# A change to a kernel

A Trainium2 kernel in Tile for eight cores. Each change is traced through the code before it is run; then its result is given, and at the end why.

## The inputs

From the reference program:

~~~python
kernel_name = 'mk_adaln_d1_jaxref_r4_50fd78'
~~~

The reference program's inputs, by name, type and shape, before any split over the cores:

~~~text
L0_attn_x: bfloat16 [8, 1024, 256]
L0_attn_W_q: bfloat16 [256, 256]
L0_attn_W_k: bfloat16 [256, 256]
L0_attn_W_v: bfloat16 [256, 256]
L0_attn_W_o: bfloat16 [256, 256]
L0_attn_W_down_kv: bfloat16 [256, 64]
L0_attn_W_up_k: bfloat16 [64, 256]
L0_attn_W_up_v: bfloat16 [64, 256]
L0_ffn_w_gate: bfloat16 [704, 256]
L0_ffn_w_up: bfloat16 [704, 256]
L0_ffn_w_down: bfloat16 [256, 704]
L0_c: bfloat16 [8, 256]
L0_wmod: bfloat16 [256, 1536]
~~~

## The kernel

This version passes the check below. Lines that stand in the diff are not repeated here, as marked.

~~~python
import numpy as np
from concourse import mybir, bass
F = mybir.dt.float32
B = mybir.dt.bfloat16
R = mybir.dt.float32r
I32 = mybir.dt.int32
AF = mybir.ActivationFunctionType
AX = mybir.AxisListType
OP = mybir.AluOpType
PSUM = bass.MemoryType.PSUM
DRAM = bass.MemoryType.DRAM
S, D, H, HD, DL, INNER = 1024, 256, 16, 16, 64, 704
NT = 8
WIN = 2
NEG = -3.0e38
# ... lines 16 to 24 stand in the diff
    t = np.arange(S)
    Erow = np.exp(0.01 * (t - 511.5)).astype(np.float32)
    d = np.arange(128)
    di, dj = d[:, None], d[None, :]
    Dpp = np.where(di >= dj, 1.0, np.exp(-0.02 * (dj - di))).astype(np.float32)
# ... lines 30 to 38 stand in the diff
        tc.tile_pool(name="pm", bufs=1, space=PSUM) as pm,
# ... lines 40 to 77 stand in the diff
        V.scalar_tensor_tensor(out=sc[:], in0=th[:], scalar=1.0, in1=c[:], op0=OP.add, op1=OP.mult)
        V.tensor_scalar(out=sc[:], in0=sc[:], scalar1=0.5, scalar2=None, op0=OP.mult)
# ... lines 80 to 87 stand in the diff
                T.matmul(pmod[:, j], lhsT=wmod[:, k, j * 128:(j + 1) * 128], rhs=schl[:, k], start=k == 0, stop=k == 1)
# ... lines 89 to 119 stand in the diff
                for i, nme in enumerate(("W_k", "W_v")):
# ... lines 121 to 222 stand in the diff
            V.tensor_scalar(out=scl[:], in0=bm[:], scalar1=float(np.float32(1 / 6)), scalar2=floor, op0=OP.mult, op1=OP.max)
            inv = pool.tile([P, nb], F, name="inv" + tag)
# ... lines 225 to 291 stand in the diff
            pn = ps_misc([16, 128], B)
            T.transpose(pn[:], nm[:], ident[:])
            nmT = wk.tile([16, 128], B, name="nmT")
# ... lines 295 to 365 stand in the diff
                T.transpose(ph[0:w_, i], hq[:, i * 128:i * 128 + w_], ident[:])
            hqT = wk.tile([128, 6, 128], B, name="hqT")
# ... lines 368 to 391 stand in the diff
~~~

## The check

Each version is built for the chip and then run in the instruction-level simulator with its race detector on. The run must end, and the outputs must be finite and agree with the reference within bounds. A version can fail by a data race, a semaphore race, a deadlock, NaN or inf, wrong values, a read of memory that it has not written, or a refusal by the build. The simulator fills memory that was never written with NaN and refuses most reads of bytes that still belong to an earlier tile. Tile gives a tile its slot at its first write; tiles of one tag take their slots in the order in which the code first writes them, while other ready work may be reordered; a deadlock over slots is found when the kernel is built.

## Change 1, to the kernel above

~~~diff
--- before.py
+++ after.py
@@ -16,9 +16,8 @@
 MAGIC = float(1.5 * 2 ** 22)
 def input_shard_spec():
     ax = ("core_a", "core_b", "hbm")
-    return {"L0_attn_x": (ax, None, None), "L0_c": (ax, None)}
-def head(hp):
-    return 2 * (hp % 8) + hp // 8
+    return {"L0_attn_x": (ax, None, None), "L0_c": (ax, None), "L0_ffn_w_gate": (ax, None),
+            "L0_ffn_w_up": (ax, None), "L0_ffn_w_down": (ax, None)}
 def kernel(tc, ins, outs):
     nc = tc.nc
     V, A, G, T, SY = nc.vector, nc.scalar, nc.gpsimd, nc.tensor, nc.sync
@@ -30,9 +29,9 @@
     tabE = nc.inline_tensor(np.stack([1.0 / Erow, Erow]).astype(np.float32).reshape(1, 2, S))
     tabD = nc.inline_tensor(Dpp)
     tabI = nc.inline_tensor(np.eye(128, dtype=np.float32))
+    group = [list(range(8))]
     with (
         tc.tile_pool(name="cst", bufs=1) as cst,
-        tc.tile_pool(name="dr", bufs=1, space=DRAM) as dr,
         tc.tile_pool(name="p1", bufs=2, space=PSUM) as p1,
         tc.tile_pool(name="p2", bufs=2, space=PSUM) as p2,
         tc.tile_pool(name="pav", bufs=1, space=PSUM) as pav,
@@ -40,38 +39,72 @@
     ):
         st_cm = tc.tile_pool(name="st", bufs=1)
         st = st_cm.__enter__()
-        wk = st
         def ps_misc(shape, dt=F):
             return pm.tile(shape, dt, name="misc", tag="misc")
         x = cst.tile([128, NT, D], B, name="x")
-        SY.dma_start(out=x[:], in_=ins["L0_attn_x"][0].rearrange("(t p) d -> p t d", p=128))
+        xin = ins["L0_attn_x"][0].rearrange("(t p) d -> p t d", p=128)
+        SY.dma_start(out=x[:, 0:4], in_=xin[:, 0:4])
+        A.dma_start(out=x[:, 4:8], in_=xin[:, 4:8])
         c = st.tile([128, 2], B, name="c")
-        A.dma_start(out=c[:], in_=ins["L0_c"][0].rearrange("(k p) -> p k", p=128))
+        SY.dma_start(out=c[:], in_=ins["L0_c"][0].rearrange("(k p) -> p k", p=128))
         wmod = st.tile([128, 2, 6 * D], B, name="wmod")
         SY.dma_start(out=wmod[:], in_=ins["L0_wmod"].rearrange("(k p) n -> p k n", p=128))
+        identf = cst.tile([128, 128], F, name="identf")
+        G.dma_start(out=identf[:], in_=tabI[:])
         w4 = {}
-        for i, nme in enumerate(("W_k", "W_v", "W_q", "W_o")):
+        for nme in ("W_k", "W_v", "W_q", "W_o"):
             w = st.tile([128, 2, D], B, name=nme)
-            (A if i < 2 else SY).dma_start(out=w[:], in_=ins["L0_attn_" + nme].rearrange("(k p) n -> p k n", p=128))
+            A.dma_start(out=w[:], in_=ins["L0_attn_" + nme].rearrange("(k p) n -> p k n", p=128))
             w4[nme] = w
         wdn = st.tile([128, 2, DL], B, name="wdn")
-        A.dma_start(out=wdn[:], in_=ins["L0_attn_W_down_kv"].rearrange("(k p) n -> p k n", p=128))
-        wup = st.tile([64, 2, D], B, name="wup")
-        A.dma_start(out=wup[:, 0], in_=ins["L0_attn_W_up_k"][:, :])
-        A.dma_start(out=wup[:, 1], in_=ins["L0_attn_W_up_v"][:, :])
-        identf = cst.tile([128, 128], F, name="identf")
-        G.dma_start(out=identf[:], in_=tabI[:])
-        ident = cst.tile([128, 128], B, name="ident")
-        V.tensor_copy(ident[:], identf[:])
+        SY.dma_start(out=wdn[:], in_=ins["L0_attn_W_down_kv"].rearrange("(k p) n -> p k n", p=128))
+        wup = st.tile([128, 2, D], B, name="wup")
+        for i in range(2):
+            SY.dma_start(out=wup[64 * i:64 * i + 64, 0], in_=ins["L0_attn_W_up_k"][:, :])
+            SY.dma_start(out=wup[64 * i:64 * i + 64, 1], in_=ins["L0_attn_W_up_v"][:, :])
         Dm = cst.tile([128, 128], F, name="Dm")
         G.dma_start(out=Dm[:], in_=tabD[:])
         EE = st.tile([128, 2, S], F, name="EE")
         G.dma_start(out=EE[:], in_=tabE[:].broadcast_to([128, 2, S]))
-        wg = st.tile([88, 2, 8, D], B, name="wg")
-        G.dma_start(out=wg[:, 0], in_=ins["L0_ffn_w_gate"].rearrange("(r p) k -> p r k", p=88))
-        G.dma_start(out=wg[:, 1], in_=ins["L0_ffn_w_up"].rearrange("(r p) k -> p r k", p=88))
-        wd = st.tile([128, 2, INNER], B, name="wd")
-        G.dma_start(out=wd[:], in_=ins["L0_ffn_w_down"].rearrange("(r p) k -> p r k", p=128))
+        wg = st.tile([88, 2, D], B, name="wg")
+        G.dma_start(out=wg[:, 0], in_=ins["L0_ffn_w_gate"][:, :])
+        G.dma_start(out=wg[:, 1], in_=ins["L0_ffn_w_up"][:, :])
+        wd = st.tile([32, INNER], B, name="wd")
+        G.dma_start(out=wd[:], in_=ins["L0_ffn_w_down"][:, :])
+        ident = cst.tile([128, 128], B, name="ident")
+        V.tensor_copy(ident[:], identf[:])
+        halfs = cst.tile([128, NT], F, name="halfs")
+        V.memset(halfs[:], -0.5)
+        QK = [cst.tile([128, 8, S], B, name=f"QK{v}") for v in range(4)]
+        KL, KU, QL, QU = QK
+        KZ = cst.tile([128, 128], B, name="KZ")
+        onesr = st.tile([1, S], B, name="onesr")
+        V.memset(onesr[:], 1.0)
+        V.memset(KZ[:], 0.0)
+        for p in range(2):
+            SY.dma_start(out=KZ[64 * p + 48:64 * p + 49, :], in_=onesr[0:1, 0:128])
+            for v in range(2):
+                SY.dma_start(out=QK[v][64 * p + 48:64 * p + 49], in_=onesr[:].unsqueeze(1).broadcast_to([1, 8, S]))
+        def ln_stats(pool, src, n, tag):
+            sx = pool.tile([128, n, 6], F, name="sx" + tag)
+            mv = pool.tile([128, n, 2], F, name="mv" + tag)
+            for i in range(n):
+                V.bn_stats(out=sx[:, i], in_=src[:, i])
+                V.bn_aggr(out=mv[:, i], in_=sx[:, i])
+            ve = pool.tile([128, n], F, name="ve" + tag)
+            V.tensor_scalar(out=ve[:], in0=mv[:, :, 1], scalar1=1e-5, scalar2=None, op0=OP.add)
+            rs = pool.tile([128, n], F, name="rs" + tag)
+            G.tensor_tensor(out=rs[:], in0=ve[:], in1=halfs[:, 0:n], op=OP.pow)
+            return mv, rs
+        phs = [p2.tile([128, S], F, name="s2", tag="s2") for _ in range(2)]
+        for g in range(2):
+            mv, rs = ln_stats(st, x[:, 4 * g:4 * g + 4], 4, f"a{g}")
+            for i in range(4):
+                tt = 4 * g + i
+                xn = st.tile([128, D], F, name=f"xn{tt % 4}")
+                V.tensor_scalar(out=xn[:], in0=x[:, tt], scalar1=mv[:, i, 0:1], scalar2=rs[:, i:i + 1], op0=OP.subtract, op1=OP.mult)
+                for k in range(2):
+                    T.transpose(phs[k][:, tt * 128:(tt + 1) * 128], xn[:, k * 128:(k + 1) * 128], identf[:])
         th = st.tile([128, 2], F, name="th")
         A.activation(th[:], c[:], AF.Tanh, scale=0.5)
         sc = st.tile([128, 2], F, name="sc")
@@ -80,8 +113,6 @@
         schl = st.tile([128, 2, 2], B, name="schl")
         V.tensor_copy(schl[:, :, 0], sc[:])
         V.tensor_tensor(out=schl[:, :, 1], in0=sc[:], in1=schl[:, :, 0], op=OP.subtract)
-        scb = st.tile([128, 2, 2, 128], B, name="scb")
-        V.tensor_copy(scb[:], schl[:].unsqueeze(3).broadcast_to([128, 2, 2, 128]))
         pmod = ps_misc([128, 4, 2])
         for j in range(4):
             for k in range(2):
@@ -89,31 +120,9 @@
         modT = st.tile([128, 4], F, name="modT")
         V.tensor_reduce(out=modT[:], in_=pmod[:], axis=AX.X, op=OP.add)
         V.tensor_scalar(out=modT[:, 2:4], in0=modT[:, 2:4], scalar1=1.0, scalar2=None, op0=OP.add)
-        modr = cst.tile([128, 4, D], F, name="modr")
-        pmr = p2.tile([128, 4, D], F, name="s2", tag="s2")
-        for n in range(2):
-            for k in range(2):
-                for hl in range(2):
-                    T.matmul(pmr[:, 2 * n:2 * n + 2], lhsT=scb[:, k, hl], rhs=wmod[:, k, 512 + 512 * n:1024 + 512 * n],
-                             start=k == 0 and hl == 0, stop=k == 1 and hl == 1)
-        V.tensor_copy(modr[:], pmr[:])
-        V.tensor_scalar(out=modr[:, 2], in0=modr[:, 2], scalar1=1.0, scalar2=None, op0=OP.add)
-        for g in (0, 3):
-            sg = wk.tile([128, D], F, name="sg")
-            V.tensor_scalar(out=sg[:], in0=modr[:, g], scalar1=0.0, scalar2=2.0, op0=OP.is_ge, op1=OP.mult)
-            ab = wk.tile([128, D], F, name="ab")
-            V.tensor_scalar(out=ab[:], in0=modr[:, g], scalar1=-1.0, scalar2=None, op0=OP.mult)
-            V.tensor_tensor(out=ab[:], in0=ab[:], in1=modr[:, g], op=OP.max)
-            V.tensor_scalar(out=ab[:], in0=ab[:], scalar1=0.25, scalar2=None, op0=OP.max)
-            V.scalar_tensor_tensor(out=modr[:, g], in0=sg[:], scalar=-1.0, in1=ab[:], op0=OP.add, op1=OP.mult)
-        ga, sb_, cb1, gb = (modr[:, i] for i in range(4))
-        wqf = st.tile([128, 2, D], F, name="wqf")
-        V.tensor_copy(wqf[:], w4["W_q"][:])
-        wdnf = st.tile([128, 2, DL], F, name="wdnf")
-        V.tensor_copy(wdnf[:], wdn[:])
-        wupf = st.tile([64, 2, D], F, name="wupf")
-        V.tensor_scalar(out=wupf[:, 0], in0=wup[:, 0], scalar1=0.0625, scalar2=None, op0=OP.mult)
-        V.tensor_copy(wupf[:, 1], wup[:, 1])
+        sahl = st.tile([128, 2, 2], B, name="sahl")
+        V.tensor_copy(sahl[:, :, 0], modT[:, 0:2])
+        V.tensor_tensor(out=sahl[:, :, 1], in0=modT[:, 0:2], in1=sahl[:, :, 0], op=OP.subtract)
         pat = p1.tile([128, 2, D], F, name="s1", tag="s1")
         for mt in range(2):
             for kt in range(2):
@@ -121,102 +130,112 @@
                     T.matmul(pat[:, mt, kt * 128:(kt + 1) * 128], lhsT=w4[nme][:, kt, mt * 128:(mt + 1) * 128], rhs=ident[:],
                              start=i == 0, stop=i == 1)
         AT = st.tile([128, 2, D], F, name="AT")
-        V.tensor_copy(AT[:], pat[:])
-        pb = ps_misc([128, 2, DL])
+        A.copy(AT[:], pat[:])
+        wdnf = st.tile([128, 2, DL], F, name="wdnf")
+        A.copy(wdnf[:], wdn[:])
+        pb = p1.tile([128, 2, DL], F, name="s1", tag="s1")
         for kt in range(2):
             for mt in range(2):
                 T.matmul(pb[:, kt], lhsT=AT[:, mt, kt * 128:(kt + 1) * 128], rhs=wdnf[:, mt], start=mt == 0, stop=mt == 1)
-        Bw = st.tile([128, 2, DL], F, name="Bw")
-        V.tensor_copy(Bw[:], pb[:])
-        wof = cst.tile([128, 2, D], F, name="wof")
-        wo_p = st.tile([128, 2, D], B, name="wo_p")
-        for hp in range(16):
-            h = head(hp)
-            r0 = (hp % 8) * 16
-            G.dma_start(out=wo_p[r0:r0 + 16, hp // 8], in_=ins["L0_attn_W_o"][h * 16:h * 16 + 16, :])
-        V.tensor_tensor(out=wof[:], in0=wo_p[:], in1=ga.unsqueeze(1).broadcast_to([128, 2, D]), op=OP.mult)
-        epsc = cst.tile([128, NT], F, name="epsc")
-        V.memset(epsc[:], -0.5)
-        def ln_stats(src, n, tag):
-            sx = wk.tile([128, n, 6], F, name="sta" + tag)
-            mv = wk.tile([128, n, 2], F, name="mv" + tag)
-            for i in range(n):
-                V.bn_stats(out=sx[:, i], in_=src[:, i])
-                V.bn_aggr(out=mv[:, i], in_=sx[:, i])
-            ve = wk.tile([128, n], F, name="ve" + tag)
-            V.tensor_scalar(out=ve[:], in0=mv[:, :, 1], scalar1=1e-5, scalar2=None, op0=OP.add)
-            rs = wk.tile([128, n], F, name="rs" + tag)
-            G.tensor_tensor(out=rs[:], in0=ve[:], in1=epsc[:, 0:n], op=OP.pow)
-            return mv, rs
-        mv, rs = ln_stats(x, NT, "a")
-        hT = st.tile([128, 2, S], F, name="hT")
-        phs = [p2.tile([128, S], F, name="s2", tag="s2") for _ in range(2)]
-        for tt in range(NT):
-            xn = wk.tile([128, D], F, name="xn")
-            V.tensor_scalar(out=xn[:], in0=x[:, tt], scalar1=mv[:, tt, 0:1], scalar2=rs[:, tt:tt + 1], op0=OP.subtract, op1=OP.mult)
-            for k in range(2):
-                T.transpose(phs[k][:, tt * 128:(tt + 1) * 128], xn[:, k * 128:(k + 1) * 128], identf[:])
+        BB = st.tile([128, 2, 2, 2, DL], B, name="BB")
+        for i in range(2):
+            A.copy(BB[:, 0, :, i], pb[:])
+        for i in range(2):
+            V.tensor_tensor(out=BB[:, 1, :, i], in0=pb[:], in1=BB[:, 0, :, 0], op=OP.subtract)
+        def bb(hl, k):
+            return BB[:, hl, k].rearrange("p a b -> p (a b)")
+        wqp = st.tile([128, 2, 2, 128], B, name="wqp")
+        wupk = st.tile([128, 2, 128], B, name="wupk")
+        for mt in range(2):
+            for k in range(2):
+                V.tensor_copy(wqp[:, k, mt].rearrange("p (pa r pr) -> p pa r pr", pa=2, r=16),
+                              w4["W_q"][:, k, mt * 128:mt * 128 + 128].rearrange("p (pr pa r) -> p pa r pr", pa=2, r=16))
+            V.tensor_scalar(out=wupk[:, mt].rearrange("p (pa r pr) -> p pa r pr", pa=2, r=16),
+                            in0=wup[:, 0, mt * 128:mt * 128 + 128].rearrange("p (pr pa r) -> p pa r pr", pa=2, r=16),
+                            scalar1=0.0625, scalar2=None, op0=OP.mult)
+        pbi = ps_misc([128, 3, 2])
+        for mt in range(2):
+            for k in range(2):
+                T.matmul(pbi[:, mt], lhsT=wqp[:, k, mt], rhs=sahl[:, k], start=k == 0, stop=k == 1)
+        for j in range(2):
+            n = 2 - j
+            for k in range(2):
+                T.matmul(pbi[:, 2, 0:n] if not j else pbi[:, 2, 0:1], lhsT=bb(j, k), rhs=sahl[:, k, 0:n], start=j == 0 and k == 0, stop=j == 1 and k == 1, skip_group_check=True)
+        bia = st.tile([128, 3], F, name="bia")
+        V.tensor_reduce(out=bia[:], in_=pbi[:], axis=AX.X, op=OP.add)
+        hhl = st.tile([128, 2, 2, S], B, name="hhl")
         for k in range(2):
-            A.activation(hT[:, k], phs[k][:], AF.Identity, scale=modT[:, 2 + k:3 + k], bias=modT[:, k:k + 1])
-        latT = st.tile([64, S], F, name="latT")
-        pl = p2.tile([64, S], F, name="s2", tag="s2")
+            A.activation(hhl[:, 0, k], phs[k][:], AF.Copy, scale=modT[:, 2 + k:3 + k])
+            V.scalar_tensor_tensor(out=hhl[:, 1, k], in0=phs[k][:], scalar=modT[:, 2 + k:3 + k], in1=hhl[:, 0, k], op0=OP.mult, op1=OP.subtract)
+        latHL = st.tile([128, S], B, name="latHL")
+        pl = p2.tile([128, S], F, name="s2", tag="s2")
         for n in range(2):
-            for k in range(2):
-                T.matmul(pl[:, n * 512:(n + 1) * 512], lhsT=Bw[:, k], rhs=hT[:, k, n * 512:(n + 1) * 512], start=k == 0, stop=k == 1)
-        A.copy(latT[:], pl[:])
-        scr = [dr.tile([2, 2, 128, S], B, name=f"scr{v}") for v in range(4)]
-        QK = [cst.tile([128, 8, S], B, name=f"QK{v}") for v in range(4)]
-        KL, KU, QL, QU = QK
-        KZ = cst.tile([128, 128], B, name="KZ")
-        onesr = st.tile([1, S], B, name="onesr")
-        V.memset(onesr[:], 1.0)
-        V.memset(KZ[:], 0.0)
-        for v in range(4):
-            G.memset(QK[v][:], 0.0)
-        for p in range(2):
-            SY.dma_start(out=KZ[64 * p + 48:64 * p + 49, :], in_=onesr[0:1, 0:128])
-            for v in range(2):
-                SY.dma_start(out=QK[v][64 * p + 48:64 * p + 49], in_=onesr[:].unsqueeze(1).broadcast_to([1, 8, S]))
-        for isq in range(2):
-            srcs = []
-            for mt in range(2):
+            ns = slice(n * 512, n * 512 + 512)
+            terms = [(bh, hl, k) for hl in range(2) for bh in range(2) for k in range(2) if not (bh and hl)]
+            for i, (bh, hl, k) in enumerate(terms):
+                T.matmul(pl[:, ns], lhsT=bb(bh, k), rhs=hhl[:, hl, k, ns], start=i == 0, stop=i == 5)
+        A.activation(latHL[:], pl[:], AF.Identity, bias=bia[:, 2:3])
+        V.scalar_tensor_tensor(out=latHL[64:128], in0=pl[64:128], scalar=bia[64:128, 2:3], in1=latHL[64:128], op0=OP.add, op1=OP.subtract)
+        seq = 0
+        for mt in range(2):
+            for isq in range(2):
                 pq = p2.tile([128, S], F, name="s2", tag="s2")
                 for n in range(2):
+                    ns = slice(n * 512, n * 512 + 512)
                     if isq:
-                        for k in range(2):
-                            T.matmul(pq[:, n * 512:(n + 1) * 512], lhsT=wqf[:, k, mt * 128:(mt + 1) * 128], rhs=hT[:, k, n * 512:(n + 1) * 512],
-                                     start=k == 0, stop=k == 1)
+                        for i in range(4):
+                            T.matmul(pq[:, ns], lhsT=wqp[:, i % 2, mt], rhs=hhl[:, i // 2, i % 2, ns], start=i == 0, stop=i == 3)
                     else:
-                        T.matmul(pq[:, n * 512:(n + 1) * 512], lhsT=wupf[:, 0, mt * 128:(mt + 1) * 128], rhs=latT[:, n * 512:(n + 1) * 512],
-                                 start=True, stop=True)
-                srcs.append(pq)
-            for lu in range(2):
-                v = 2 * isq + lu
-                e = (lu if isq else 1 - lu)
-                tmp = wk.tile([128, 2, S], F, name="tmp")
-                hi = wk.tile([128, 2, S], B, name="hi")
-                lo = wk.tile([128, 2, S], B, name="lo")
-                for mt in range(2):
-                    V.tensor_tensor(out=tmp[:, mt], in0=srcs[mt][:], in1=EE[:, e], op=OP.mult)
-                    A.copy(hi[:, mt], tmp[:, mt])
-                    (G if mt else V).tensor_tensor(out=lo[:, mt], in0=tmp[:, mt], in1=hi[:, mt], op=OP.subtract)
-                SY.dma_start(out=scr[v][0].rearrange("m p s -> p m s"), in_=hi[:])
-                SY.dma_start(out=scr[v][1].rearrange("m p s -> p m s"), in_=lo[:])
-                order = (0, 0, 1) if isq else (0, 1, 0)
-                for p in range(2):
-                    for g in range(3):
-                        src = scr[v][order[g]].rearrange("m (pr pa r) s -> pa r (m pr) s", pa=2, r=16)[p]
-                        (SY if g % 2 else A).dma_start(out=QK[v][64 * p + 16 * g:64 * p + 16 * g + 16], in_=src)
+                        T.matmul(pq[:, ns], lhsT=wupk[:, mt], rhs=latHL[:, ns], start=True, stop=True)
+                for lu in range(2):
+                    v = 2 * isq + lu
+                    e = lu if isq else 1 - lu
+                    tmp = st.tile([128, S], F, name="tmp", bufs=2)
+                    hi = st.tile([128, S], B, name="hi", bufs=3)
+                    lo = st.tile([128, S], B, name="lo", bufs=3)
+                    if isq:
+                        V.scalar_tensor_tensor(out=tmp[:], in0=pq[:], scalar=bia[:, mt:mt + 1], in1=EE[:, e], op0=OP.add, op1=OP.mult)
+                    else:
+                        V.tensor_tensor(out=tmp[:], in0=pq[:], in1=EE[:, e], op=OP.mult)
+                    A.copy(hi[:], tmp[:])
+                    (G if lu else V).tensor_tensor(out=lo[:], in0=tmp[:], in1=hi[:], op=OP.subtract)
+                    parts = (hi, hi, lo) if isq else (hi, lo, hi)
+                    for pa in range(2):
+                        for g in (0, 2, 1) if not isq else (0, 1, 2):
+                            src = parts[g][64 * pa:64 * pa + 64, :]
+                            seq += 1
+                            (SY, A)[seq % 2].dma_start(out=QK[v][64 * pa + 16 * g:64 * pa + 16 * g + 16, 4 * mt:4 * mt + 4], in_=src)
         Vt = cst.tile([128, NT, H, 33], B, name="Vt")
         G.memset(Vt[:, :, :, 32], 1.0)
         for kb in range(NT):
             pv = p1.tile([128, D], F, name="s1", tag="s1")
-            T.matmul(pv[:], lhsT=latT[:, kb * 128:(kb + 1) * 128], rhs=wupf[:, 1], start=True, stop=True)
+            T.matmul(pv[:], lhsT=latHL[:, kb * 128:(kb + 1) * 128], rhs=wup[:, 1], start=True, stop=True)
             pvh = pv[:].rearrange("p (h e) -> p h e", e=16)
             A.copy(Vt[:, kb, :, 0:16], pvh)
             V.tensor_tensor(out=Vt[:, kb, :, 16:32], in0=pvh, in1=Vt[:, kb, :, 0:16], op=OP.subtract)
-        def fp4(xin, P, nb, out, tag, down, pool, floor=1e-12):
-            N = nb * 16
+        scb = st.tile([128, 2, 2, 128], B, name="scb")
+        V.tensor_copy(scb[:], schl[:].unsqueeze(3).broadcast_to([128, 2, 2, 128]))
+        modr = cst.tile([128, 4, D], F, name="modr")
+        for n in range(2):
+            pmr = p1.tile([128, 2, D], F, name="s1", tag="s1")
+            for k in range(2):
+                for hl in range(2):
+                    T.matmul(pmr[:], lhsT=scb[:, k, hl], rhs=wmod[:, k, 512 + 512 * n:1024 + 512 * n],
+                             start=k == 0 and hl == 0, stop=k == 1 and hl == 1)
+            A.copy(modr[:, 2 * n:2 * n + 2], pmr[:])
+        V.tensor_scalar(out=modr[:, 2], in0=modr[:, 2], scalar1=1.0, scalar2=None, op0=OP.add)
+        for g in (0, 3):
+            sg = st.tile([128, D], F, name="sg")
+            V.tensor_scalar(out=sg[:], in0=modr[:, g], scalar1=0.0, scalar2=2.0, op0=OP.is_ge, op1=OP.mult)
+            ab = st.tile([128, D], F, name="ab")
+            V.tensor_scalar(out=ab[:], in0=modr[:, g], scalar1=-1.0, scalar2=None, op0=OP.mult)
+            V.tensor_tensor(out=ab[:], in0=ab[:], in1=modr[:, g], op=OP.max)
+            V.tensor_scalar(out=ab[:], in0=ab[:], scalar1=0.25, scalar2=None, op0=OP.max)
+            V.scalar_tensor_tensor(out=modr[:, g], in0=sg[:], scalar=-1.0, in1=ab[:], op0=OP.add, op1=OP.mult)
+        ga, sb_, cb1, gb = (modr[:, i] for i in range(4))
+        wof = cst.tile([128, 2, D], F, name="wof")
+        G.tensor_tensor(out=wof[:], in0=w4["W_o"][:], in1=ga.unsqueeze(1).broadcast_to([128, 2, D]), op=OP.mult)
+        def fp4(xin, P, nb, out, tag, pool, E1, down=False, floor=1e-12):
             bm = pool.tile([P, nb], F, name="bm" + tag)
             V.tensor_reduce(out=bm[:], in_=xin, axis=AX.X, op=OP.max, apply_absolute_value=True)
             scl = pool.tile([P, nb], F, name="scl" + tag)
@@ -225,67 +244,83 @@
             V.reciprocal(out=inv[:], in_=scl[:])
             if down:
                 V.tensor_scalar(out=inv[:], in0=inv[:], scalar1=float(1 - 2.0 ** -21), scalar2=None, op0=OP.mult)
-            xn_ = pool.tile([P, nb, 16], F, name="xq" + tag)
-            V.tensor_tensor(out=xn_[:], in0=xin, in1=inv[:].unsqueeze(2).broadcast_to([P, nb, 16]), op=OP.mult)
+            xs = pool.tile([P, nb, 16], F, name="xs" + tag)
+            E1.tensor_tensor(out=xs[:], in0=xin, in1=inv[:].unsqueeze(2).broadcast_to([P, nb, 16]), op=OP.mult)
             mg = pool.tile([P, nb, 16], F, name="mg" + tag)
-            V.tensor_scalar(out=mg[:].bitcast(I32), in0=xn_[:].bitcast(I32), scalar1=0x7F800000, scalar2=None, op0=OP.bitwise_and)
+            V.tensor_scalar(out=mg[:].bitcast(I32), in0=xs[:].bitcast(I32), scalar1=0x7F800000, scalar2=None, op0=OP.bitwise_and)
             V.tensor_scalar(out=mg[:], in0=mg[:], scalar1=1.0, scalar2=MAGIC, op0=OP.max, op1=OP.mult)
-            V.tensor_tensor(out=xn_[:], in0=xn_[:], in1=mg[:], op=OP.add)
-            V.tensor_tensor(out=xn_[:], in0=xn_[:], in1=mg[:], op=OP.subtract)
-            V.tensor_tensor(out=out, in0=xn_[:], in1=scl[:].unsqueeze(2).broadcast_to([P, nb, 16]), op=OP.mult)
-        gu = cst.tile([128, 2, 2, INNER], R, name="gu")
+            E1.tensor_tensor(out=xs[:], in0=xs[:], in1=mg[:], op=OP.add)
+            E1.tensor_tensor(out=xs[:], in0=xs[:], in1=mg[:], op=OP.subtract)
+            E1.tensor_tensor(out=out, in0=xs[:], in1=scl[:].unsqueeze(2).broadcast_to([P, nb, 16]), op=OP.mult)
+        def blk(ap):
+            return ap.rearrange("p (b e) -> p b e", e=16)
+        guS = st.tile([128, 2, 2, 88], R, name="guS")
         for m in range(2):
-            for r in range(8):
-                wq_ = wk.tile([88, D], F, name="wq_")
-                fp4(wg[:, m, r].rearrange("p (b e) -> p b e", e=16), 88, 16, wq_[:].rearrange("p (b e) -> p b e", e=16), "w", True, wk)
-                pw = ps_misc([128, 2, 88])
-                for k in range(2):
-                    T.transpose(pw[:, k], wq_[:, k * 128:(k + 1) * 128], identf[0:88, 0:88])
-                A.copy(gu[:, m, :, r * 88:(r + 1) * 88], pw[:])
+            wq_ = st.tile([88, D], F, name="wq_")
+            fp4(blk(wg[:, m]), 88, 16, blk(wq_[:]), "w", st, G, True)
+            pw = ps_misc([128, 2, 88])
+            for k in range(2):
+                T.transpose(pw[:, k], wq_[:, k * 128:(k + 1) * 128], identf[0:88, 0:88])
+            A.copy(guS[:, m], pw[:])
+        wdS = st.tile([128, 6, 32], B, name="wdS")
+        wq_ = st.tile([32, INNER], F, name="wdq")
+        fp4(blk(wd[:]), 32, 44, blk(wq_[:]), "d", st, G, True)
+        pw = ps_misc([128, 6, 32])
+        for i in range(6):
+            w_ = min(128, INNER - i * 128)
+            T.transpose(pw[0:w_, i], wq_[:, i * 128:i * 128 + w_], identf[0:32, 0:32])
+        V.memset(wdS[64:128, 5], 0.0)
+        V.tensor_copy(wdS[:, 0:5], pw[:, 0:5])
+        V.tensor_copy(wdS[0:64, 5], pw[0:64, 5])
+        gu = cst.tile([128, 8, 2, 2, 88], R, name="gu")
+        wdR = st.tile([128, 8, 6, 32], B, name="wdR")
+        with tc.collective(replica_groups=group, shared_outs=[gu[:], wdR[:]], sems=2) as cc:
+            cc.remote_dma_broadcast_einops(gu[:].rearrange("p r m k n -> p r (m k n)"), guS[:].rearrange("p m k n -> p (m k n)"),
+                                           remote_sem=cc.sems[0], repeat="R p f -> S p R f")
+            cc.remote_dma_broadcast_einops(wdR[:].rearrange("p r i n -> p r (i n)"), wdS[:].rearrange("p i n -> p (i n)"),
+                                           remote_sem=cc.sems[1], repeat="R p f -> S p R f")
+            cc.wait_inc(cc.sems[0], 16, acquire=[gu[:]])
+            cc.wait_inc(cc.sems[1], 16, acquire=[wdR[:]])
         wdT = cst.tile([128, 6, D], B, name="wdT")
-        for r in range(2):
-            wq_ = wk.tile([128, INNER], F, name="wdq")
-            fp4(wd[:, r].rearrange("p (b e) -> p b e", e=16), 128, 44, wq_[:].rearrange("p (b e) -> p b e", e=16), "d", True, wk)
-            for i in range(6):
-                w_ = min(128, INNER - i * 128)
-                pw = ps_misc([128, 128])
-                T.transpose(pw[0:w_], wq_[:, i * 128:i * 128 + w_], identf[:])
-                V.scalar_tensor_tensor(out=wdT[0:w_, i, r * 128:(r + 1) * 128], in0=pw[0:w_], scalar=0.5, in1=gb[0:w_, r * 128:(r + 1) * 128], op0=OP.mult, op1=OP.mult)
-        outl = cst.tile([128, NT, D], B, name="outl")
+        for r in range(8):
+            rc = slice(32 * r, 32 * r + 32)
+            V.scalar_tensor_tensor(out=wdT[:, :, rc], in0=wdR[:, r], scalar=0.5, in1=gb[:, rc].unsqueeze(1).broadcast_to([128, 6, 32]), op0=OP.mult, op1=OP.mult)
         st_cm.__exit__(None, None, None)
         wk_cm = tc.tile_pool(name="wk", bufs=2, reuse_waits="tile")
         wk = wk_cm.__enter__()
-        pt_cm = tc.tile_pool(name="pt", bufs=4, reuse_waits="tile")
-        ptp = pt_cm.__enter__()
-        def pass1(qt):
-            sd = wk.tile([128, H, 128], F, name="sd")
-            md = wk.tile([128, H], F, name="md")
-            mo = wk.tile([128, H], F, name="mo")
+        p1st = {}
+        def pass1_diag(qt, g):
+            if g == 0:
+                p1st[qt] = (wk.tile([128, 8, 2, 128], F, name="sd"), wk.tile([128, H], F, name="md"), wk.tile([128, H], F, name="mo"))
+            sd, md, mo = p1st[qt]
             qs = slice(qt * 128, qt * 128 + 128)
-            for p in range(2):
-                r = slice(64 * p, 64 * p + 64)
-                for g in range(2):
-                    pd = p1.tile([128, 4, 128], F, name="s1", tag="s1")
-                    for j in range(4):
-                        T.matmul(pd[:, j], lhsT=QL[r, 4 * g + j, qs], rhs=KL[r, 4 * g + j, qs], start=True, stop=True)
-                    hs = slice(8 * p + 4 * g, 8 * p + 4 * g + 4)
-                    V.tensor_tensor(out=sd[:, hs], in0=pd[:], in1=Dm[:].unsqueeze(1).broadcast_to([128, 4, 128]), op=OP.mult)
-                    V.tensor_reduce(out=md[:, hs], in_=sd[:, hs], axis=AX.X, op=OP.max)
+            pds = [p1.tile([128, 4, 128], F, name="s1", tag="s1") for _ in range(2)]
+            for j in range(4):
+                for p in range(2):
+                    r = slice(64 * p, 64 * p + 49)
+                    T.matmul(pds[p][:, j], lhsT=QL[r, 4 * g + j, qs], rhs=KL[r, 4 * g + j, qs], start=True, stop=True)
+            for p in range(2):
+                V.tensor_tensor(out=sd[:, 4 * g:4 * g + 4, p], in0=pds[p][:], in1=Dm[:].unsqueeze(1).broadcast_to([128, 4, 128]), op=OP.mult)
+            V.tensor_reduce(out=md[:, 8 * g:8 * g + 8], in_=sd[:, 4 * g:4 * g + 4], axis=AX.X, op=OP.max)
+        def pass1_off(qt, pr):
+            sd, md, mo = p1st[qt]
+            qs = slice(qt * 128, qt * 128 + 128)
             lo_b, hi_b = max(0, qt - WIN), min(NT - 1, qt + WIN)
-            for pr in range(8):
-                for p in range(2):
-                    r = slice(64 * p, 64 * p + 64)
-                    po = p1.tile([128, 512], F, name="s1", tag="s1")
-                    n = 0
-                    if qt > lo_b:
-                        w_ = (qt - lo_b) * 128
-                        T.matmul(po[:, 0:w_], lhsT=QL[r, pr, qs], rhs=KL[r, pr, lo_b * 128:qt * 128], start=True, stop=True)
-                        n = w_
-                    if hi_b > qt:
-                        w_ = (hi_b - qt) * 128
-                        T.matmul(po[:, n:n + w_], lhsT=QU[r, pr, qs], rhs=KU[r, pr, (qt + 1) * 128:(hi_b + 1) * 128], start=True, stop=True)
-                        n += w_
-                    V.tensor_reduce(out=mo[:, 8 * p + pr:8 * p + pr + 1], in_=po[:, 0:n], axis=AX.X, op=OP.max)
+            pos = [p1.tile([128, 512], F, name="s1", tag="s1") for _ in range(2)]
+            wl, wh = (qt - lo_b) * 128, (hi_b - qt) * 128
+            for p in range(2):
+                r = slice(64 * p, 64 * p + 49)
+                if wl:
+                    T.matmul(pos[p][:, 0:wl], lhsT=QL[r, pr, qs], rhs=KL[r, pr, lo_b * 128:qt * 128], start=True, stop=True)
+            for p in range(2):
+                r = slice(64 * p, 64 * p + 49)
+                if wh:
+                    T.matmul(pos[p][:, wl:wl + wh], lhsT=QU[r, pr, qs], rhs=KU[r, pr, (qt + 1) * 128:(hi_b + 1) * 128], start=True, stop=True)
+            for p in range(2):
+                V.tensor_reduce(out=mo[:, 2 * pr + p:2 * pr + p + 1], in_=pos[p][:, 0:wl + wh], axis=AX.X, op=OP.max)
+        def pass1_end(qt):
+            sd, md, mo = p1st[qt]
+            qs = slice(qt * 128, qt * 128 + 128)
             nm = wk.tile([128, H], B, name="nm")
             V.tensor_tensor(out=mo[:], in0=mo[:], in1=md[:], op=OP.max)
             V.tensor_scalar(out=nm[:], in0=mo[:], scalar1=-1.0, scalar2=None, op0=OP.mult)
@@ -295,71 +330,90 @@
             V.tensor_copy(nmT[:], pn[:])
             for p in range(2):
                 for i, q in enumerate((QL, QU)):
-                    (SY if i else G).dma_start(out=q[64 * p + 48:64 * p + 49, :, qs], in_=nmT[8 * p:8 * p + 8, :])
-            return sd
-        def pass2(qt, sd):
+                    SY.dma_start(out=q[64 * p + 48:64 * p + 49, :, qs], in_=nmT[:].rearrange("(a b) q -> b a q", b=2)[p])
+        p2st = {}
+        def pass2_scores(qt, pr):
+            sd = p1st[qt][0]
             qs = slice(qt * 128, qt * 128 + 128)
-            o = wk.tile([128, H, 16], F, name="o")
-            for p in range(2):
-                r = slice(64 * p, 64 * p + 64)
-                av = pav.tile([128, 8, 33], F, name="av")
-                for pr in range(8):
-                    hp = 8 * p + pr
-                    s2 = p2.tile([128, NT, 128], F, name="s2", tag="s2")
-                    T.matmul(s2[:, qt], lhsT=sd[:, hp], rhs=identf[:], is_transpose=True, start=True, stop=False, skip_group_check=True)
-                    T.matmul(s2[:, qt], lhsT=KZ[r], rhs=QL[r, pr, qs], start=False, stop=True, skip_group_check=True)
-                    for kb in range(NT):
-                        if kb == qt:
-                            continue
-                        kk, qq = (KL, QL) if kb < qt else (KU, QU)
-                        T.matmul(s2[:, kb], lhsT=kk[r, pr, kb * 128:(kb + 1) * 128], rhs=qq[r, pr, qs], start=True, stop=True, skip_group_check=True)
-                    pT = ptp.tile([128, NT, 128], B, name="pT")
-                    A.activation(pT[:], s2[:], AF.Exp)
-                    for kb in range(NT):
-                        T.matmul(av[:, pr], lhsT=pT[:, kb], rhs=Vt[:, kb, head(hp)], start=kb == 0, stop=kb == NT - 1)
+            ss = [p2.tile([128, NT, 128], F, name="s2", tag="s2") for _ in range(2)]
+            for p in range(2):
+                T.matmul(ss[p][:, qt], lhsT=sd[:, pr, p], rhs=identf[:], is_transpose=True, start=True, stop=False, skip_group_check=True)
+            for p in range(2):
+                r = slice(64 * p, 64 * p + 49)
+                T.matmul(ss[p][:, qt], lhsT=KZ[r], rhs=QL[r, pr, qs], start=False, stop=True, skip_group_check=True)
+            for kb in range(NT):
+                if kb == qt:
+                    continue
+                kk, qq = (KL, QL) if kb < qt else (KU, QU)
+                for p in range(2):
+                    r = slice(64 * p, 64 * p + 49)
+                    T.matmul(ss[p][:, kb], lhsT=kk[r, pr, kb * 128:(kb + 1) * 128], rhs=qq[r, pr, qs], start=True, stop=True, skip_group_check=True)
+            pts = []
+            for p in range(2):
+                pT = wk.tile([128, NT, 128], B, name="pT", bufs=4)
+                A.activation(pT[:], ss[p][:], AF.Exp)
+                pts.append(pT)
+            return pts
+        def pass2_av(qt, pr, pts):
+            if pr == 0:
+                p2st[qt] = wk.tile([128, H, 16], F, name="o")
+            o = p2st[qt]
+            if pr % 4 == 0:
+                p2st["av"] = pav.tile([128, 8, 33], F, name="av")
+            av = p2st["av"]
+            for p in range(2):
+                j = 2 * (pr % 4) + p
+                for kb in range(NT):
+                    T.matmul(av[:, j], lhsT=pts[p][:, kb], rhs=Vt[:, kb, 2 * pr + p], start=kb == 0, stop=kb == NT - 1)
+            if pr % 4 == 3:
                 rin = wk.tile([128, 8], F, name="rin")
                 V.reciprocal(out=rin[:], in_=av[:, :, 32])
                 oo = wk.tile([128, 8, 16], F, name="oo")
                 V.tensor_reduce(out=oo[:], in_=av[:, :, 0:32].rearrange("p h (two e) -> p h e two", two=2), axis=AX.X, op=OP.add)
-                V.tensor_tensor(out=o[:, 8 * p:8 * p + 8], in0=oo[:], in1=rin[:].unsqueeze(2).broadcast_to([128, 8, 16]), op=OP.mult)
-            return o
-        def tail(qt, o):
+                V.tensor_tensor(out=o[:, 2 * pr - 6:2 * pr + 2], in0=oo[:], in1=rin[:].unsqueeze(2).broadcast_to([128, 8, 16]), op=OP.mult)
+        def tail(qt):
+            of = p2st[qt][:].rearrange("p h e -> p (h e)")
             po = ps_misc([128, 2, 128])
-            of = o[:].rearrange("p h e -> p (h e)")
             for k in range(2):
                 T.transpose(po[:, k], of[:, k * 128:(k + 1) * 128], identf[:])
             oT = wk.tile([128, 2, 128], F, name="oT")
             A.copy(oT[:], po[:])
             px = ps_misc([128, D])
-            for k in range(2):
-                T.matmul(px[:], lhsT=oT[:, k], rhs=wof[:, k], start=k == 0, stop=k == 1)
+            T.matmul(px[:], lhsT=ident[:], rhs=x[:, qt], start=True, stop=False)
+            for k in range(2):
+                T.matmul(px[:], lhsT=oT[:, k], rhs=wof[:, k], start=False, stop=k == 1)
             x1 = wk.tile([128, 1, D], F, name="x1")
-            V.tensor_tensor(out=x1[:, 0], in0=px[:], in1=x[:, qt], op=OP.add)
-            mv2, rs2 = ln_stats(x1, 1, "b")
+            A.copy(x1[:, 0], px[:])
+            yield
+            mv2, rs2 = ln_stats(wk, x1, 1, "b")
             h2 = wk.tile([128, D], F, name="h2")
             V.tensor_scalar(out=h2[:], in0=x1[:, 0], scalar1=mv2[:, 0, 0:1], scalar2=rs2[:, 0:1], op0=OP.subtract, op1=OP.mult)
-            V.tensor_tensor(out=h2[:], in0=h2[:], in1=cb1, op=OP.mult)
-            V.tensor_tensor(out=h2[:], in0=h2[:], in1=sb_, op=OP.add)
+            G.tensor_tensor(out=h2[:], in0=h2[:], in1=cb1, op=OP.mult)
+            G.tensor_tensor(out=h2[:], in0=h2[:], in1=sb_, op=OP.add)
+            yield
             xq = wk.tile([128, D], F, name="xq")
-            fp4(h2[:].rearrange("p (b e) -> p b e", e=16), 128, 16, xq[:].rearrange("p (b e) -> p b e", e=16), "h", False, wk)
+            fp4(blk(h2[:]), 128, 16, blk(xq[:]), "h", wk, G)
+            yield
             pq = ps_misc([128, 2, 128])
             for k in range(2):
                 T.transpose(pq[:, k], xq[:, k * 128:(k + 1) * 128], identf[:])
             xT = wk.tile([128, 2, 128], R, name="xT")
             A.copy(xT[:], pq[:])
             hh = wk.tile([128, INNER], F, name="hh")
-            for c0 in range(0, INNER, 256):
-                w_ = min(256, INNER - c0)
-                pg = ps_misc([128, 2, 256])
-                for m in range(2):
-                    for k in range(2):
-                        T.matmul(pg[:, m, 0:w_], lhsT=xT[:, k], rhs=gu[:, m, k, c0:c0 + w_], start=k == 0, stop=k == 1)
-                tg = wk.tile([128, 256], F, name="tg")
-                A.activation(tg[:, 0:w_], pg[:, 0, 0:w_], AF.Tanh, scale=0.5)
-                V.scalar_tensor_tensor(out=tg[:, 0:w_], in0=tg[:, 0:w_], scalar=1.0, in1=pg[:, 0, 0:w_], op0=OP.add, op1=OP.mult)
-                V.tensor_tensor(out=hh[:, c0:c0 + w_], in0=tg[:, 0:w_], in1=pg[:, 1, 0:w_], op=OP.mult)
+            for ch in range(4):
+                pg = ps_misc([128, 2, 2, 88])
+                for k in range(2):
+                    T.matmul(pg[:].rearrange("p m r n -> p r m n"), lhsT=xT[:, k], rhs=gu[:, 2 * ch:2 * ch + 2, :, k], start=k == 0, stop=k == 1)
+                gate, up = pg[:, 0].rearrange("p r n -> p (r n)"), pg[:, 1].rearrange("p r n -> p (r n)")
+                tg = wk.tile([128, 176], F, name="tg")
+                A.activation(tg[:], gate, AF.Tanh, scale=0.5)
+                V.scalar_tensor_tensor(out=tg[:], in0=tg[:], scalar=1.0, in1=gate, op0=OP.add, op1=OP.mult)
+                V.tensor_tensor(out=hh[:, ch * 176:ch * 176 + 176], in0=tg[:], in1=up, op=OP.mult)
+                if ch % 2:
+                    yield
             hq = wk.tile([128, INNER], B, name="hq")
-            fp4(hh[:].rearrange("p (b e) -> p b e", e=16), 128, 44, hq[:].rearrange("p (b e) -> p b e", e=16), "i", False, wk, 2e-12)
+            fp4(blk(hh[:]), 128, 44, blk(hq[:]), "i", wk, G, False, 2e-12)
+            yield
             ph = ps_misc([128, 6, 128], B)
             for i in range(6):
                 w_ = min(128, INNER - i * 128)
@@ -368,24 +422,43 @@
             A.copy(hqT[:, 0:5], ph[:, 0:5])
             A.copy(hqT[0:64, 5], ph[0:64, 5])
             pf = ps_misc([128, D])
+            T.matmul(pf[:], lhsT=identf[:], rhs=x1[:, 0], start=True, stop=False)
             for i in range(6):
                 w_ = min(128, INNER - i * 128)
-                T.matmul(pf[:], lhsT=hqT[0:w_, i], rhs=wdT[0:w_, i], start=i == 0, stop=i == 5)
-            V.tensor_tensor(out=outl[:, qt], in0=pf[:], in1=x1[:, 0], op=OP.add)
-        sd = pass1(0)
-        for qt in range(NT):
-            nxt = pass1(qt + 1) if qt + 1 < NT else None
-            o = pass2(qt, sd)
-            tail(qt, o)
-            sd = nxt
-        pt_cm.__exit__(None, None, None)
+                T.matmul(pf[:], lhsT=hqT[0:w_, i], rhs=wdT[0:w_, i], start=False, stop=i == 5)
+            ot = wk.tile([128, D], B, name="ot")
+            A.copy(ot[:], pf[:])
+            every = wk.tile([128, 8, D], B, name="every")
+            with tc.collective(replica_groups=group, shared_outs=[every[:]], sems=1) as cc:
+                cc.remote_dma_broadcast_einops(every[:], ot[:], remote_sem=cc.sems[0], repeat="R p f -> S p R f")
+                cc.wait_inc(cc.sems[0], 16, acquire=[every[:]])
+            SY.dma_start(out=outs[0].rearrange("r (t p) d -> t p r d", p=128)[qt], in_=every[:])
+            yield
+        for g in range(2):
+            pass1_diag(0, g)
+        for pr in range(8):
+            pass1_off(0, pr)
+        pass1_end(0)
+        tl = None
+        for qt in range(NT + 1):
+            if qt < NT:
+                if qt + 1 < NT:
+                    pass1_diag(qt + 1, 0)
+                    pass1_diag(qt + 1, 1)
+                prev = None
+                for pr in range(8):
+                    pts = pass2_scores(qt, pr)
+                    if prev:
+                        pass2_av(qt, *prev)
+                    prev = (pr, pts)
+                    if qt + 1 < NT:
+                        pass1_off(qt + 1, pr)
+                    if tl:
+                        next(tl, None)
+                pass2_av(qt, *prev)
+                if qt + 1 < NT:
+                    pass1_end(qt + 1)
+            for _ in tl or ():
+                pass
+            tl = tail(qt) if qt < NT else None
         wk_cm.__exit__(None, None, None)
-        mine = dr.tile([S, D], B, name="mine")
-        every = dr.tile([8, S, D], B, name="every")
-        SY.dma_start(out=mine[:].rearrange("(t p) d -> p t d", p=128), in_=outl[:])
-        with tc.collective(replica_groups=[list(range(8))], shared_outs=[every[:]], sems=1) as cc:
-            (recv,) = cc.sems
-            inc = cc.remote_dma_broadcast_einops(every[:], mine[:], remote_sem=recv, repeat="R s d -> S R s d")
-            cc.wait_inc(recv, inc if isinstance(inc, int) else 16, acquire=[every[:]])
-        for r in range(8):
-            (SY if r % 2 else A).dma_start(out=outs[0][r], in_=every[r])
~~~

### Trace

1. The hunks in order.
   - `input_shard_spec` now shards the gate, up and down weights over the eight cores. `head` is deleted.
   - The DRAM pool is deleted and `group` is added.
   - Loads: `wup` becomes `[128, 2, D]`, loaded twice. `wg` shrinks to `[88, 2, D]` and `wd` to `[32, INNER]`. The QK tiles and ones rows move up, and `for v in range(4): G.memset(QK[v][:], 0.0)` disappears.
   - LN and modulation: the scale is folded into `hhl`, the shift into `bia` through `sahl` and `pbi`. `modr` moves later, in two `s1` tiles.
   - Latent: `BB` holds hi and lo parts twice, and `latHL` has hi in rows 0-63, lo in 64-127.
   - Q and K: permuted `wqp` and `wupk`, then direct SBUF-to-SBUF DMAs into QK.
   - FFN weights: quantised per shard, exchanged through `gu` and `wdR` with two semaphores.
   - Attention: `pass1` splits into diag, off and end. Row slices become `64 * p` to `64 * p + 49`, and heads interleave as `2 * pr + p`.
   - Tail: a generator, residuals by identity matmul, and one collective per `qt` through `every`.

2. Shard shapes. Rows 704/8 = 88 match `wg`, and 256/8 = 32 match `wd`. After the transposes, `guS` is `[128, 2, 2, 88]` and `wdS` is `[128, 6, 32]`. For `i = 5`, `w_ = 704 - 640 = 64`; rows 64-127 come from `V.memset(wdS[64:128, 5], 0.0)`, so every byte sent is written. `wdT[:, :, rc]` for r = 0, 3, 7 covers columns 0-31, 96-127, 224-255. This closes.

3. PSUM. `p1` holds 2 banks, `p2` two tiles of 4 KiB (4 banks), `pav` 1, `pm` 1: 8 in all. `pg` is 2·2·88·4 = 1408 bytes and `pw` at `[128, 6, 32]` is 768 bytes, each inside a bank. The two `phs` tiles hold both `s2` slots until the `hhl` reads, after which `pl` is written; nothing between those points asks for a third. No cycle over slots appears here.

4. Do two row tiles write one bank? In `pass1_diag`, `pds[p]` is a separate tile for each p; `pos[p]` and `ss[p]` likewise. The Trainium skill's PSUM page warns of row tiles of different position in one bank. Within `ss[1]` the first write at `qt` is a 128-row transpose, and the later ones all start at partition 64. Nothing in these pairs puts p = 0 and p = 1 in one bank.

5. Latent arithmetic. `bb(bh, k)` flattens `[2, 64]` to 128 columns, so `pl` carries the latent twice. `terms` has 8 combinations less the 2 with both lo, hence 6, matching `stop=i == 5`. The lower half of `latHL` is biased and rounded by `A.activation`; the upper half is rewritten as the residual. `wupk` and `wup[:, 1]` hold their 64 rows twice, so hi and lo sum. In `pbi[:, 2]`, j = 0 writes 2 columns with start at k = 0, and j = 1 adds into column 0. This is consistent.

6. Permutation. `(pr pa r)` becomes `(pa r pr)`, so output partition is `64·pa + 4·r + pr`. The DMA source `parts[g][64 * pa:64 * pa + 64, :]` read in order is (r, pr, s), and its destination is 16 partitions by 4 pairs by S. Element order agrees. The counts agree too, 64·1024 = 16·4·1024; the shapes differ, and builder tolerance of that is not settled by a visible line, although the `nmT` DMA already goes from 8 partitions to one row of 8 by 128.

7. Engine legality. G's elementwise operands include `tmp`, `hi`, `h2`, `modr`, `w4`, `xs`, `inv`, `mg`, `scl`, all in SBUF. The fp4 inputs on G are `wg`, `wd`, `h2`, `hh`, also SBUF. PSUM reads such as `pl`, `pq`, `pb` sit on V or A. Closed.

8. Which QK bytes are written now that the memset is gone? The transfers write `QK[v][64 * pa + 16 * g:64 * pa + 16 * g + 16, ...]` with g = 0, 1, 2: rows 0-47 and 64-111, for mt = 0 (pairs 0-3) and mt = 1 (pairs 4-7). The ones rows come from `for v in range(2): SY.dma_start(out=QK[v][64 * p + 48:64 * p + 49], ...)`, so v = 0 and 1 only. With `KL, KU, QL, QU = QK`, these are KL and KU. Rows 48 and 112 of QL (v = 2) and QU (v = 3) have no writer here.

9. Who else writes row 48 of QL and QU? Only `pass1_end(qt)`: `SY.dma_start(out=q[64 * p + 48:64 * p + 49, :, qs], ...)`, at columns `qs`. The first trip is `pass1_diag(0, 0)`, then `pass1_diag(0, 1)`, then eight `pass1_off(0, pr)`, then `pass1_end(0)`.

10. What does `pass1_diag(0, 0)` read? With p = 0, `r = slice(0, 49)`, j = 0: `lhsT=QL[0:49, 0, 0:128]`. That is 49 partitions, 0 to 48, and partition 48 columns 0-127 have not been written. With p = 1, `slice(64, 113)` includes row 112, equally unwritten. Before the change the slice was 64 rows, but the memset made row 48 zero, so the ones row of KL contributed nothing.

11. Could the slice of 49 be harmless because the other operand is zero? KL row 48 is 1.0, from `onesr`, so the product takes the unwritten value at full weight. `KZ` concerns pass 2 only. The `pass1_off(0, pr)` reads of `QU[r, pr, qs]` meet the same gap. Could `pass1_end` run first? It needs `mo` and `md`, which derive from these matmuls, so the writer depends on the reader. For qt = 4, `pass1_diag(4, 0)` reads columns 512-639 before `pass1_end(4)`; the same happens up to qt = 7.

12. Does some other tile supply those bytes? The QK tiles come from `cst`, a pool with `bufs=1` that stays open for the whole kernel, and each has its own name. No earlier tile occupies them, so the bytes are never-written memory, filled with NaN. In pass 2, by contrast, row 48 holds `nm` before the read, so the 49-row slice is right there.

13. The remaining places, briefly. Per-`qt` collectives use `every` with two slots and one semaphore; the wait is 16 with `acquire=[every[:]]`. How the collective protects a slot on a remote core is not in the printed lines. `p1st` and `p2st` entries for `qt` and `qt + 1` fit `bufs=2`. `pT` has 4 slots and two pairs live at once.

14. Weighing. The read of QL rows 48 and 112 in the first `pass1_diag` matmuls happens on every schedule, with no writer able to precede it. It comes ahead of any tail collective. The failure is a read of memory never written; the same NaN would otherwise pass into the row maximum and the output. The forecast is a failure of that kind, with NaN the nearest alternative label.

Verdict before the run: it reads memory that it has not written, or goes out of bounds (chance of passing: 4 in 100).

### Result

The version read memory that it had not written, or went out of bounds.

~~~text
concourse.bass_interp.WorkerFailure: Worker process crashed during simulation: 1 (exit code 1), 3 (exit code 1), 5 (exit code 1), 7 (exit code 1), 8 (exit code 1)
Worker 1 raised RuntimeError: Attempt to read data for sbuf tensor QK2_154 (id: 24) accessed memory that's partially uninitialized
(The other workers' errors are in this exception's `raised`, and on stderr.)
~~~

## Trying a fix

Steps 8 to 11 found it: worker 1's `QK2_154` is `QK[2]`, that is `QL`, "partially uninitialized" at partitions 48 and 112. Pass 1 must read only the 48 data rows, since its result produces row 48. `pass1_off` has the same slip for `QU`.

~~~diff
--- before.py
+++ after.py
@@ -298,5 +298,5 @@
             for j in range(4):
                 for p in range(2):
-                    r = slice(64 * p, 64 * p + 49)
+                    r = slice(64 * p, 64 * p + 48)
                     T.matmul(pds[p][:, j], lhsT=QL[r, 4 * g + j, qs], rhs=KL[r, 4 * g + j, qs], start=True, stop=True)
             for p in range(2):
@@ -310,9 +310,9 @@
             wl, wh = (qt - lo_b) * 128, (hi_b - qt) * 128
             for p in range(2):
-                r = slice(64 * p, 64 * p + 49)
+                r = slice(64 * p, 64 * p + 48)
                 if wl:
                     T.matmul(pos[p][:, 0:wl], lhsT=QL[r, pr, qs], rhs=KL[r, pr, lo_b * 128:qt * 128], start=True, stop=True)
             for p in range(2):
-                r = slice(64 * p, 64 * p + 49)
+                r = slice(64 * p, 64 * p + 48)
                 if wh:
                     T.matmul(pos[p][:, wl:wl + wh], lhsT=QU[r, pr, qs], rhs=KU[r, pr, (qt + 1) * 128:(hi_b + 1) * 128], start=True, stop=True)
~~~

Groups 0, 1 and 2 of the hi and lo transfers fill rows 0-47 and 64-111, exactly what pass 1 now reads. The dropped product was ones times zero in the old kernel, so the maxima keep their meaning. Pass 2 keeps 49 rows, after `pass1_end` has filled them. No space or slot is added. The remaining risk is a fault the stop hid, chiefly in the per-`qt` collectives or the values of the tail. Chance of passing: 79 in 100.

The patched version passed the check.

The run confirms the cause: with pass 1 at 48 rows the check ends with good values, though the patched version was not run on a chip. It cures the fault, because the unwritten rows are no longer read, and it gives up only the 49-row slices of pass 1. No run tested the two changed lines of `pass1_off` apart from the one in `pass1_diag`. The code shows no other read of rows 48 and 112 of `QL` or `QU` ahead of their write.

## Why change 1 failed

The check refuses most reads of SBUF bytes that no instruction has written, and it refused this one; the rule comes from the message and the stated check. In the kernel before, the deleted `for v in range(4): G.memset(QK[v][:], 0.0)` protected the 64-row slices: it left a zero against the ones row.

On a chip (not run), row 48 holds leftover bytes; they enter the estimated maximum and also the diagonal scores kept in `sd`. `pass2_scores` reuses those scores, while it recomputes the other blocks with row 48 written, so the softmax does not cancel the added term, and the harm depends on those bytes.

The trace in hindsight. The forecast of the trace was right, and by the real cause; steps 8 to 11 decided it, and they hold.

Step 6 left the builder's tolerance of the `parts` DMA shapes open; the patched version keeps that DMA, so build and simulator accept it. Step 13 left the reuse of `every` on a remote core open, on lines not printed; the patched version keeps those collectives and its simulator run raises no objection, which settles nothing for a chip.

To carry over. When a change deletes a whole-tile memset, list the remaining writers of all the rows and columns that are still read, and check that each read has a writer that can come before it; one that depends on the result of that read cannot.
